# A change to a kernel

A Trainium2 kernel in raw Bass. Each change is traced through the code before it is run; then its result is given, and at the end why.

## The inputs

From the reference program:

~~~python
kernel_name = 'mk_perceiver_d1_seqx_r2_d00bf1'
~~~

The reference program's inputs, by name, type and shape:

~~~text
x: float32 [1, 512, 512]
ctx_1024: float32 [1, 8192, 512]
L0_xattn_Wq: float32 [512, 512]
L0_xattn_bq: float32 [512]
L0_xattn_Wk: float32 [512, 512]
L0_xattn_bk: float32 [512]
L0_xattn_Wv: float32 [512, 512]
L0_xattn_bv: float32 [512]
L0_xattn_Wo: float32 [512, 512]
L0_xattn_bo: float32 [512]
L0_attn_W_Q: float32 [512, 512]
L0_attn_W_K: float32 [512, 512]
L0_attn_W_V: float32 [512, 512]
L0_attn_W_O: float32 [512, 512]
L0_attn_q_ln_w: float32 [32]
L0_attn_q_ln_b: float32 [32]
L0_attn_k_ln_w: float32 [32]
L0_attn_k_ln_b: float32 [32]
L0_attn_sparse_W_V: float32 [16, 32, 128]
L0_attn_sparse_W_O: float32 [16, 128, 32]
L0_ffn_Wg: float32 [512, 8]
L0_ffn_W1: float32 [8, 512, 1024]
L0_ffn_b1: float32 [8, 1024]
L0_ffn_W2: float32 [8, 1024, 512]
L0_ffn_b2: float32 [8, 512]
~~~

## The kernel

This version passes the check below. Parts that the changes do not touch are left out, as marked.

~~~python
from contextlib import ExitStack
import concourse.bass as bass
from concourse import mybir
F32 = mybir.dt.float32
F32R = mybir.dt.float32r
BF16 = mybir.dt.bfloat16
U32 = mybir.dt.uint32
ALU = mybir.AluOpType
ACT = mybir.ActivationFunctionType
AX = mybir.AxisListType
P = 128
D = 512
DC = D // P
N = 512
NT = N // P
M = 8192
CH = 512
NCH = M // CH
KT = CH // P
H = 16
HD = D // H
HG = P // HD
G = H // HG
SCALE = HD ** -0.5
EPS = 1e-5
KEEP = 128
TOPM = 128
E = 8
FF = 1024
# ... lines 30 to 35 stand in the diff
ITEMS = ([("k", 0), ("k", 1)]
         + [item for m in range(BLOCKS - 1)
            for item in (("k", 2 * m + 2), ("k", 2 * m + 3), ("v", 2 * m), ("v", 2 * m + 1))]
# ... lines 39 to 42 left out
def f32(ap):
    return ap.bitcast(F32)
def allocators(nc, stack, tag):
    def sb(name, shape, dt=F32):
        return stack.enter_context(nc.sbuf_tensor(f"{tag}_{name}", shape, dt))
    def pb(name, shape, dt=F32):
        return stack.enter_context(nc.psum_tensor(f"{tag}_{name}", shape, dt))
    def sem(name):
        return stack.enter_context(nc.semaphore(f"{tag}_{name}"))
    return sb, pb, sem
def split_product(pe, out, a, b, last=True, first=True):
    n = len(a)
    for i in range(n):
        (ah, al), (bh, bl) = a[i], b[i]
        pe.matmul(out, ah, bh, start=(first and i == 0), stop=False)
        pe.matmul(out, ah, bl, start=False, stop=False)
        mm = pe.matmul(out, al, bh, start=False, stop=(last and i == n - 1))
    return mm
def split_chunk(pool, c, i):
# ... lines 62 to 64 left out
    if i >= RING:
        pool.wait_ge(c.s_out, 4 * (i - RING + 1))
    pool.tensor_copy(c.hi[b], raw[:, :, :]).then_inc(c.s_hi, 1)
# ... lines 68 to 75 stand in the diff
        std = sb("std", [P, NT])
        rstd = sb("rstd", [P, NT])
        h = sb("h", [P, NT, D])
        hT = sb("hT", [P, DC, N])
        tp = [pb(f"tp{i}", [P, N]) for i in range(2)]
        qp = [pb(f"qp{i}", [P, N]) for i in range(2)]
        x_in, wq_in, wk_in, wv_in, small_in = (sem(n) for n in ("x_in", "wq_in", "wk_in", "wv_in", "small_in"))
        s_const, s_ident = sem("const"), sem("ident")
        s_stats, s_var, s_std, s_rstd, s_h = sem("stats"), sem("var"), sem("std"), sem("rstd"), sem("h")
        s_tp, s_hT, s_q, s_qT, s_qhi, s_qlo, s_whi, s_wlo = (
            sem(n) for n in ("tp", "hT", "q", "qT", "qhi", "qlo", "whi", "wlo"))
        block = stack.enter_context(nc.Block())
        @block.sync
        def _(sp):
            def weights(name):
                return c.dram[name].rearrange("(k p) o -> p k o", p=P)
            sp.dma_start(c.x[:, :, :], c.dram["x"].rearrange("(t p) d -> p t d", p=P)).then_inc(x_in, 16)
            sp.dma_start(w_raw["wq"][:, :, :], weights("WqT")).then_inc(wq_in, 16)
            sp.dma_start(c.raw[0][:, :, :], c.dram["ctx"][0]).then_inc(c.ctx_in[0], 16)
            sp.dma_start(w_raw["wk"][:, :, :], weights("WkT")).then_inc(wk_in, 16)
            sp.dma_start(w_raw["wv"][:, :, :], weights("WvT")).then_inc(wv_in, 16)
            sp.wait_ge(c.s_lo, 1)
            sp.dma_start(c.raw[1][:, :, :], c.dram["ctx"][1]).then_inc(c.ctx_in[1], 16)
            sp.wait_ge(small_in, 64)
        @block.gpsimd
        def _(pool):
            pool.memset(c.ident[:, :], 0.0).then_inc(s_ident, 1)
            pool.wait_ge(s_ident, 1)
            pool.affine_select(out=c.ident[:, :], in_=c.ident[:, :], compare_op=ALU.not_equal, fill=1.0,
                               base=0, pattern=[[-1, P]], channel_multiplier=1).then_inc(s_ident, 1)
            pool.memset(c.ones[:, :], 1.0).then_inc(s_const, 1)
            pool.memset(c.one_row[:, :], 1.0).then_inc(s_const, 1)
            pool.wait_ge(s_const, 2)
            split_chunk(pool, c, 0)
            pool.wait_ge(s_whi, 2)
            pool.tensor_tensor(c.wv_lo[:, :, :], w_raw["wv"][:, :, :], f32(c.wv_hi[:, :, :]), ALU.subtract).then_inc(s_const, 1)
            split_chunk(pool, c, 1)
# ... lines 113 to 149 left out
        def _(pe):
            pe.wait_ge(s_ident, 2)
            pe.wait_ge(s_h, NT)
            for k in range(DC):
# ... lines 154 to 157 left out
                mm.then_inc(s_tp, 1)
            pe.wait_ge(wq_in, 16)
            pe.wait_ge(s_hT, DC)
            for g in range(G):
                if g >= 2:
                    pe.wait_ge(s_qT, g - 1)
                for k in range(DC):
                    mm = pe.matmul(qp[g % 2][:, :], w_raw["wq"][:, k, g * P:(g + 1) * P], hT[:, k, :],
# ... lines 166 to 169 left out
            for g in range(G):
                if g >= 2:
                    pe.wait_ge(c.k_lo_done, g - 1)
# ... lines 173 to 178 stand in the diff
    for t in range(NT):
        dve.wait_ge(s_stats, t + 1)
        dve.bn_aggr(mv[:, t, :], stats[:, t, :]).then_inc(s_stats, 1)
    dve.wait_ge(s_stats, 2 * NT)
    dve.tensor_scalar(std[:, :], mv[:, :, 1], EPS, None, ALU.add).then_inc(s_var, 1)
# ... lines 184 to 186 left out
    for t in range(NT):
        dve.tensor_scalar(h[:, t, :], x[:, t, :], mv[:, t, 0:1], rstd[:, t:t + 1],
                          ALU.subtract, ALU.mult).then_inc(s_h, 1)
def project_context(nc, c):
    STEPS = BLOCKS * PER_BLOCK
    AHEAD = 4
# ... lines 193 to 196 left out
    def count(kind, o):
# ... lines 198 to 207 left out
    with ExitStack() as stack:
        sb, pb, sem = allocators(nc, stack, "ctx")
        hi, lo, k_hi, k_lo, proj = c.hi, c.lo, c.k_hi, c.k_lo, c.proj
# ... lines 211 to 214 left out
        best = sb("best", [P, H * NT, BLOCKS])
        dif = pb("dif", [P, 2 * CH])
        tot = [pb(f"tot{i}", [P, 2 * CH]) for i in range(2)]
        s_out, k_hi_done, k_lo_done = c.s_out, c.k_hi_done, c.k_lo_done
        v_done, s_pair, s_dif, s_size, s_tot, s_max, s_best, s_stack = (
            sem(n) for n in ("v_done", "pair", "dif", "size", "tot", "max", "best", "stack"))
        k_hi_out = [[sem(f"k_hi_out{b}{w}") for w in range(2)] for b in range(2)]
        k_lo_out = [sem(f"k_lo_out{w}") for w in range(2)]
        v_out = [sem(f"v_out{w}") for w in range(2)]
        block = stack.enter_context(nc.Block())
        def place(i):
            m, r = divmod(i, PER_BLOCK)
            return m, r // (2 * NT), r // 2 % NT, r % 2
        @block.sync
        def _(sp):
            def load(i):
                sp.wait_ge(c.s_lo, i - 1)
                sp.dma_start(c.raw[i % 2][:, :, :], c.dram["ctx"][ITEMS[i][1]]).then_inc(c.ctx_in[i % 2], 16)
            load(2)
            for o in range(4 * len(ITEMS)):
                kind, n = ITEMS[o // 4]
                at = o % 4
# ... lines 237 to 241 left out
                if kind == "k":
                    sp.wait_ge(k_hi_done, count("k", o + 1))
# ... lines 244 to 276 left out
        def _(pe):
            def project(o, part):
                kind, n = ITEMS[o // 4]
                b, at, out = o // 4 % RING, o % 4, proj[o % 2][:, :]
# ... lines 281 to 289 left out
                if kind == "k":
                    first = [(c.wk_hi[:, k, cols], c.wk_lo[:, k, cols]) for k in ks]
# ... lines 292 to 378 left out
        src, dst = part[HD * j:HD * j + HD, :, :], stacks[HD * place:HD * place + HD, j::HG, :]
# ... lines 380 to 386 left out
    s_set, s_turned = sem("set"), sem("turned")
    @block.vector
    def _(dve):
        flat = best[:, :, :].rearrange("p h t -> p (h t)")
        parts = shift[:, MROW:].rearrange("p (i two) -> p i two", two=2)
        dve.memset(shift[:, 0:MROW], 0.0).then_inc(s_set, 1)
        dve.tensor_scalar(shift_hi[:, :], flat, -1.0, None, ALU.mult).then_inc(s_set, 1)
        dve.wait_ge(s_set, 2)
        dve.tensor_copy(parts[:, :, 0], f32(shift_hi[:, :])).then_inc(s_set, 1)
        dve.scalar_tensor_tensor(out=parts[:, :, 1], in0=flat, scalar=-1.0, in1=f32(shift_hi[:, :]),
                                 op0=ALU.mult, op1=ALU.subtract).then_inc(s_set, 1)
        for h in range(0, H, 2):
            dve.wait_ge(s_turned, h + 1)
            dve.tensor_copy(c.stacks[MROW:MROW + 2, h, :], rows[h % 4][MROW:MROW + 2, :]).then_inc(s_row[0], 1)
    @block.scalar
    def _(act):
        for h in range(1, H, 2):
            act.wait_ge(s_turned, h + 1)
            act.activation(c.stacks[MROW:MROW + 2, h, :], rows[h % 4][MROW:MROW + 2, :], ACT.Copy).then_inc(s_row[1], 1)
    @block.tensor
    def _(pe):
        pe.wait_ge(s_set, 4)
        for h in range(H):
            if h >= 4:
                pe.wait_ge(s_row[h % 2], h // 2 - 1)
            for t in range(NT):
                i = h * NT + t
                mm = pe.transpose(rows[h % 4][0:MROW + 2, t * P:(t + 1) * P], shift[:, 2 * i:2 * i + MROW + 2], c.ident[:, :])
            mm.then_inc(s_turned, 1)
        for half in range(2):
            pe.wait_ge(s_row[half], H // 2)
def attend_context(nc, c):
    CHUNKS = 3
    BODY = CHUNKS * KT
    TILES = NCH * KT
    LOOPS = NCH // CHUNKS
    REST = TILES - LOOPS * BODY
    RING = UNIT = BODY // 2
# ... lines 425 to 429 left out
    with ExitStack() as stack:
        sb, pb, sem = allocators(nc, stack, "att")
# ... lines 432 to 441 left out
        s_ones, s_sc, s_exp, s_pv, s_add, s_sum, s_whole = (
            sem(n) for n in ("ones", "sc", "exp", "pv", "add", "sum", "whole"))
# ... lines 444 to 447 left out
        block = stack.enter_context(nc.Block())
        rows = [sc[i // 2][:, i % 2 * N:i % 2 * N + N] for i in range(4)]
        maximum_rows(nc, block, c, sem, c.neg, shift, shift_hi, rows, s_row)
        @block.gpsimd
        def _(pool):
            for b in range(CHUNKS):
                pool.memset(f32(kst[b][MROW:MROW + 2, :, :]), 1.0).then_inc(s_ones, 1)
# ... lines 455 to 561 left out
        def _(dve):
            def add(g, i, u):
# ... lines 564 to 576 left out
            def normalise(g):
# ... lines 578 to 581 left out
                dve.tensor_tensor(c.aoT[:, g, :], whole[:, :], rs[:, :], ALU.mult).then_inc(s_norm, 1)
                dve.wait_ge(s_norm, g + 1)
                dve.tensor_scalar(c.aoT[:, g, :], c.aoT[:, g, :], c.bv[:, g:g + 1], None, ALU.add).then_inc(s_out, 1)
            for g in range(G):
# ... lines 586 to 589 left out
                with dve.Fori(1, LOOPS) as i:
                    for u in range(BODY):
                        add(g, i, u)
                for u in range(TILES - REST, TILES):
                    add(g, 0, u)
                dve.wait_ge(s_pv, TILES * (g + 1))
                if g:
                    dve.wait_ge(s_norm, g)
# ... lines 598 to 611 stand in the diff
            sem(n) for n in ("mm", "x", "stats", "var", "std", "h", "tp", "hT"))
        block = stack.enter_context(nc.Block())
        @block.tensor
        def _(pe):
            pe.wait_ge(w_in, 16)
            for t in range(NT):
                if bias is not None:
                    pe.matmul(acc[t][:, :], c.one_row[:, :], bias, start=True, stop=False)
                for k in range(DC):
                    mm = pe.matmul(acc[t][:, :], srcT[:, k, t * P:(t + 1) * P], w[:, k, :],
# ... lines 622 to 627 left out
            mm.then_inc(s_tp, 1)
# ... lines 629 to 650 left out
        def _(act):
            for t in range(NT):
                act.wait_ge(s_var, t + 1)
                act.activation(std[:, t:t + 1], std[:, t:t + 1], ACT.Sqrt).then_inc(s_std, 1)
            act.wait_ge(s_tp, 1)
            for k in range(DC // 2, DC):
                act.activation(hT[:, k, :], tp[:, k, :], ACT.Copy).then_inc(s_hT, 1)
            act.wait_ge(s_hT, DC // 2)
# ... lines 659 to 664 left out
def self_projections(nc, c):
    with ExitStack() as stack:
        sb, pb, sem = allocators(nc, stack, "sp")
        total = sb("total", [P, NT * H])
        mean = sb("mean", [P, NT * H])
        spread = sb("spread", [P, NT * H])
# ... lines 671 to 675 left out
        hi = sb("hi", [P, G, N], F32R)
# ... lines 677 to 680 left out
        s_raw, s_cen, s_sq, s_var, s_std, s_nrm, s_tp, s_full, s_hi, s_lo, s_v, s_val, s_ones = (
            sem(n) for n in ("raw", "cen", "sq", "var", "std", "nrm", "tp", "full", "hi", "lo", "v", "val", "ones"))
        s_copy_act, s_copy_dve, s_copy_dma = sem("copy_act"), sem("copy_dve"), sem("copy_dma")
        s_step = sem("step")
        block = stack.enter_context(nc.Block())
# ... lines 686 to 688 left out
        def wide(ap):
            return ap[:, :].unsqueeze(2).broadcast_to([P, NT * H, HD])
        @block.sync
        def _(sp):
            for n, (stacks, second_hi, _, _) in enumerate(KINDS):
                sp.wait_ge(s_hi, G * (n + 1))
                stack_copies(sp, stacks, f32(hi[:, :, :]), second_hi, s_copy_dma)
            sp.wait_ge(s_copy_dma, 16 * 2 * HG)
# ... lines 697 to 729 left out
            def step(instruction):
                nonlocal steps
                steps += 1
                instruction.then_inc(s_step, 1)
                dve.wait_ge(s_step, steps)
# ... lines 735 to 807 left out
        def _(pool):
            pool.memset(f32(c.skst[MROW:MROW + 2, :, :]), 1.0).then_inc(s_ones, 1)
            pool.wait_ge(s_ones, 1)
def self_attend(nc, c):
    STEPS = HG * NT
    LEAD = STEPS + NT
    with ExitStack() as stack:
        sb, pb, sem = allocators(nc, stack, "sa")
# ... lines 816 to 820 left out
        rows = pb("rows", [P, N])
# ... lines 822 to 824 left out
        s_full, s_max, s_set, s_hi, s_parts, s_t, s_row, s_sc, s_exp, s_pv, s_rs, s_out = (
            sem(n) for n in ("full", "max", "set", "hi", "parts", "t", "row", "sc", "exp", "pv", "rs", "out"))
        block = stack.enter_context(nc.Block())
        @block.tensor
        def _(pe):
# ... lines 830 to 849 left out
            def weighted(T):
# ... lines 851 to 858 left out
                for j in range(HG):
                    at = slice(HD * j, HD * j + HD)
# ... lines 861 to 894 left out
        def _(dve):
            parts = shift[:, MROW:].rearrange("p (i two) -> p i two", two=2)
            dve.memset(shift[:, 0:MROW], 0.0).then_inc(s_set, 1)
            def normalise(g):
# ... lines 899 to 903 left out
                dve.tensor_tensor(c.aoT[:, g, :], o[:, :], rs[:, :], ALU.mult).then_inc(s_out, 1)
            for h in range(H):
                for i in range(NT * h, NT * h + NT):
                    dve.wait_ge(s_full, i + 1)
                    dve.tensor_reduce(c.neg[:, h, i % NT:i % NT + 1], full[i % 2][:, :], AX.X, ALU.max).then_inc(s_max, 1)
                at = slice(NT * h, NT * h + NT)
                best = c.neg[:, h, :]
                dve.wait_ge(s_max, NT * (h + 1))
                dve.tensor_scalar(shift_hi[:, at], best, -1.0, None, ALU.mult).then_inc(s_hi, 1)
                dve.wait_ge(s_hi, h + 1)
                dve.tensor_copy(parts[:, at, 0], f32(shift_hi[:, at])).then_inc(s_parts, 1)
                dve.scalar_tensor_tensor(out=parts[:, at, 1], in0=best, scalar=-1.0, in1=f32(shift_hi[:, at]),
                                         op0=ALU.mult, op1=ALU.subtract).then_inc(s_parts, 1)
                if h % HG == 2 and h // HG >= 2:
                    normalise(h // HG - 2)
            for g in (G - 2, G - 1):
                normalise(g)
            dve.wait_ge(s_out, G)
# ... lines 922 to 929 stand in the diff
        bo = sb("bo", [P, HG, HD])
        flat = sb("flat", [P, G, N])
        z = sb("z", [P, 2, N])
        left = sb("left", [P, 2, N])
        top = sb("top", [P, 2, 8])
        zs = sb("zs", [P, 2, N])
        zp = [pb(f"zp{i}", [P, N]) for i in range(2)]
        yp = [pb(f"yp{g}", [P, N]) for g in range(G)]
# ... lines 938 to 943 stand in the diff
            dst = flat[HD * i:HD * i + HD, :, :].rearrange("d b (t g j) -> d b t g j", g=G, j=HG)[:, :, :, :, j]
            src = c.aoT[HD * j:HD * j + HD, :, :].rearrange("d g (b i t) -> d b i t g", i=HG, t=rows_per_block)[:, :, i, :, :]
            return dst, src
        @block.sync
        def _(sp):
            for j in range(HG):
# ... lines 950 to 960 stand in the diff
                pool.tensor_copy(bo[rows, :, :], om[rows, :].unsqueeze(1).broadcast_to([64, HG, HD])).then_inc(s_bo, 1)
                pool.wait_ge(s_bo, 3 * half + 1)
                pool.affine_select(out=bo[rows, :, :], in_=bo[rows, :, :], compare_op=ALU.is_ge, fill=0.0, base=0,
                                   pattern=[[-H, HG], [0, HD]], channel_multiplier=1).then_inc(s_bo, 1)
                pool.wait_ge(s_bo, 3 * half + 2)
                pool.affine_select(out=bo[rows, :, :], in_=bo[rows, :, :], compare_op=ALU.is_ge, fill=0.0, base=H - 1,
                                   pattern=[[H, HG], [0, HD]], channel_multiplier=-1).then_inc(s_bo, 1)
            pool.wait_ge(s_bo, 6)
        @block.vector
        def _(dve):
            dve.wait_ge(w_in, 16 * 3 * HG)
            dve.tensor_reduce(vm[:, :], wv[:, :, :], AX.X, ALU.add).then_inc(s_vm, 1)
            dve.tensor_reduce(om[:, :], wo[:, :, :], AX.X, ALU.add).then_inc(s_om, 1)
            dve.wait_ge(s_om, 1)
            dve.tensor_scalar(om[:, :], om[:, :], 1.0 / TOPM, None, ALU.mult).then_inc(s_om, 1)
            dve.wait_ge(s_vm, 1)
            dve.wait_ge(s_zero, 1)
            for j in range(HG):
                rows = slice(HD * j, HD * j + HD)
# ... lines 980 to 1004 left out
        def _(pe):
# ... lines 1006 to 1013 left out
            for g in range(G):
                pe.wait_ge(s_zs, g // 2 + 1)
                rows = slice(64 * (g % 2), 64 * (g % 2) + 64)
                pe.matmul(yp[g][:, :], bo[rows, :, :].rearrange("p j d -> p (j d)"), zs[rows, g // 2, :],
                          start=True, stop=True).then_inc(s_y, 1)
        @block.scalar
        def _(act):
            for j in range(HG // 2):
# ... lines 1022 to 1028 stand in the diff
                act.wait_ge(s_y, g + 1)
                act.activation(c.yT[:, g, :], yp[g][:, :], ACT.Copy).then_inc(s_yT, 1)
            act.wait_ge(s_yT, G)
def route(nc, c):
    with ExitStack() as stack:
        sb, pb, sem = allocators(nc, stack, "rt")
# ... lines 1035 to 1040 stand in the diff
        ri = sb("ri", [P, NT])
        prob = sb("prob", [P, NT, E])
# ... lines 1043 to 1059 stand in the diff
            sp.dma_start(wg[:, :, :], c.dram["Wg"].rearrange("(k p) e -> p k e", p=P)).then_inc(w_in, 16)
            sp.dma_start(b2[:, :], c.dram["b2"]).then_inc(w_in, 16)
            sp.dma_start(c.b1[:, :, :], c.dram["b1"]).then_inc(w_in, 16)
            sp.wait_ge(w_in, 48)
# ... lines 1064 to 1070 stand in the diff
            for t in range(NT):
# ... lines 1072 to 1087 stand in the diff
            act.activation(scT[:, :], tp[0:E, :], ACT.Copy).then_inc(s_scT, 1)
        @block.vector
        def _(dve):
            steps = 0
            def step(instruction):
                nonlocal steps
                steps += 1
                instruction.then_inc(s_step, 1)
# ... lines 1096 to 1103 stand in the diff
            dve.wait_ge(s_exp, 1)
            step(dve.tensor_reduce(su[:, :], ex[:, :, :], AX.X, ALU.add))
            step(dve.reciprocal(ri[:, :], su[:, :]))
            step(dve.tensor_tensor(prob[:, :, :], ex[:, :, :], wide(ri[:, :]), ALU.mult))
            for t in range(NT):
# ... lines 1109 to 1229 stand in the diff
        c.ident = sb("ident", [P, P])
        c.ones = sb("ones", [P, HD])
        c.one_row = sb("one_row", [1, P])
        c.x = sb("x", [P, NT, D])
        c.hT = sb("hT", [P, DC, N])
        c.bq, c.bk, c.bv = sb("bq", [P, DC]), sb("bk", [P, DC]), sb("bv", [P, DC])
        c.bo = sb("bo", [1, D])
        c.neg = sb("neg", [P, H, NT])
        c.stacks = sb("stacks", [P, H, N], F32R)
        with ExitStack() as first:
            sb, pb, sem = allocators(nc, first, "f")
# ... lines 1241 to 1252 left out
                sem(n) for n in ("hi", "lo", "out", "k_hi_done", "k_lo_done"))
            prepare(nc, c)
            project_context(nc, c)
        with ExitStack() as own:
            sb, pb, sem = allocators(nc, own, "o")
            c.swoT = sb("swoT", [P, DC, D])
            c.aoT = sb("aoT", [P, G, N])
            c.yT = sb("yT", [P, G, N])
            c.wo_in, c.sq_in, c.sk_in, c.sv_in, c.so_in, c.aff_in = (
                sem(n) for n in ("wo_in", "sq_in", "sk_in", "sv_in", "so_in", "aff_in"))
            with ExitStack() as attention:
                sb, pb, sem = allocators(nc, attention, "a")
                c.swqT, c.swkT, c.swvT = (sb(n, [P, DC, D]) for n in ("swqT", "swkT", "swvT"))
                c.aff = sb("aff", [P, 4])
                c.woT = sb("woT", [P, DC, D])
                attend_context(nc, c)
                add_and_normalise(nc, c, "xo", c.aoT, c.woT, c.wo_in, c.hT, bias=c.bo[:, :])
                c.skst = sb("skst", [STK + 2, H, N], F32R)
                c.sval = sb("sval", [P, NT, D])
                self_projections(nc, c)
# ... lines 1273 to 1288 stand in the diff
    import numpy as _np
    import concourse.bacc as _bacc
    from concourse import mybir as _mybir
# ... lines 1292 to 1311 left out
    dram = {n: nc.dram_tensor(f"in_{n}", v.shape, _mybir.dt.from_np(v.dtype), kind="ExternalInput").ap()
            for n, v in arrays.items()}
    dram["out"] = nc.dram_tensor("out_0", (N, D), F32, kind="ExternalOutput").ap()
# ... lines 1315 to 1317 left out
~~~

## The check

Each version is built for the chip and then run in the instruction-level simulator with its race detector on. The run must end, and the outputs must be finite and agree with the reference within bounds. A version can fail by a data race, a semaphore race, a deadlock, NaN or inf, wrong values, a read of memory that it has not written, or a refusal by the build. The simulator fills memory that was never written with NaN and refuses most reads of bytes that still belong to an earlier tile.

## Change 1, to the kernel above

~~~diff
--- before.py
+++ after.py
@@ -30,6 +30,9 @@
 FC = FF // P
 NEG = -3.0e38
 STK = 3 * HD
+SPILL = 7
+AHEAD = 3
+XIN = 4
 RING = 3
 BLOCKS = NCH // 2
 PER_BLOCK = G * NT * 2
@@ -68,8 +71,12 @@
     pool.wait_ge(c.s_hi, i + 1)
     pool.tensor_tensor(c.lo[b], raw[:, :, :], f32(c.hi[b]), ALU.subtract).then_inc(c.s_lo, 1)
 def prepare(nc, c):
+    used = []
     with ExitStack() as stack:
-        sb, pb, sem = allocators(nc, stack, "prep")
+        sb, pb, _ = allocators(nc, stack, "prep")
+        def sem(name):
+            used.append(nc.alloc_semaphore(name=f"prep_{name}"))
+            return used[-1]
         w_raw = {n: sb(f"{n}_raw", [P, DC, D]) for n in ("wq", "wk", "wv")}
         stats = sb("stats", [P, NT, 6])
         mv = sb("mv", [P, NT, 2])
@@ -173,6 +180,7 @@
                 split_product(pe, c.proj[g % 2][:, :],
                               [(c.wk_hi[:, k, g * P:(g + 1) * P], c.wk_lo[:, k, g * P:(g + 1) * P]) for k in range(DC)],
                               [(c.hi[0][:, k, :], c.lo[0][:, k, :]) for k in range(DC)]).then_inc(c.s_out, 1)
+    nc.clear_and_free_semaphores(used)
 def layer_norm(dve, x, h, stats, mv, std, rstd, s_stats, s_var, s_std, s_rstd, s_h):
     for t in range(NT):
         dve.bn_stats(stats[:, t, :], x[:, t, :]).then_inc(s_stats, 1)
@@ -598,14 +606,14 @@
                 dve.tensor_copy(whole[:, :], o[:, :]).then_inc(s_whole, 1)
             normalise(G - 1)
             dve.wait_ge(s_out, G)
-def add_and_normalise(nc, c, name, srcT, w, w_in, hT, bias=None):
+def add_and_normalise(nc, c, name, srcT, w, w_in, hT, bias=None, h=None):
     with ExitStack() as stack:
         sb, pb, sem = allocators(nc, stack, name)
         stats = sb("stats", [P, NT, 6])
         mv = sb("mv", [P, NT, 2])
         std = sb("std", [P, NT])
         rstd = sb("rstd", [P, NT])
-        h = sb("h", [P, NT, D])
+        h = sb("h", [P, NT, D]) if h is None else h
         acc = [pb(f"acc{t}", [P, D]) for t in range(NT)]
         tp = pb("tp", [P, DC, N])
         s_mm, s_x, s_stats, s_var, s_std, s_h, s_tp, s_hT = (
@@ -922,8 +930,9 @@
 def sparse_mix(nc, c):
     with ExitStack() as stack:
         sb, pb, sem = allocators(nc, stack, "mix")
-        wv = c.raw1[:, 0:H * TOPM // FF, :].rearrange("p k (h m) -> p (k h) m", m=TOPM)
-        wo = c.raw2[:, 0:HD * TOPM // D, :].rearrange("p k (d m) -> p (k d) m", m=TOPM)
+        wv = c.w1[AHEAD - 1][:, 0:H * TOPM // FF, :].rearrange("p k (h m) -> p (k h) m", m=TOPM)
+        wo = c.w2[AHEAD - 1][:, 0:HD * TOPM // D, :].rearrange("p k (d m) -> p (k d) m", m=TOPM)
+        blank = sb("blank", [P, D])
         vm = sb("vm", [P, H])
         om = sb("om", [P, HD])
         bv = sb("bv", [P, HG * H])
@@ -938,6 +947,7 @@
         w_in, s_zero, s_vm, s_om, s_bv, s_bo, s_zp, s_z, s_zs, s_y, s_yT = (
             sem(n) for n in ("w_in", "zero", "vm", "om", "bv", "bo", "zp", "z", "zs", "y", "yT"))
         s_top, s_left, s_flat_act, s_flat_dve = sem("top"), sem("left"), sem("flat_act"), sem("flat_dve")
+        s_blank, s_wiped = sem("blank"), sem("wiped")
         block = stack.enter_context(nc.Block())
         def regroup(j, i):
             rows_per_block = N // H
@@ -950,11 +960,20 @@
                 sp.dma_start(wv[HD * j:HD * j + HD, :, :], c.dram["spVT"]).then_inc(w_in, 16)
             for j in range(2 * HG):
                 sp.dma_start(wo[H * j:H * j + H, :, :], c.dram["spOT"]).then_inc(w_in, 16)
-            sp.wait_ge(s_vm, 1)
-            sp.wait_ge(s_om, 1)
+            for e in range(AHEAD):
+                if e == AHEAD - 1:
+                    sp.wait_ge(s_vm, 1)
+                    sp.wait_ge(s_om, 1)
+                sp.dma_start(c.w1[e][:, :, :], c.dram["W1"][e].rearrange("(k p) f -> p k f", p=P)).then_inc(c.in1[e], 16)
+                sp.dma_start(c.w2[e][:, :, :], c.dram["W2"][e].rearrange("(k p) d -> p k d", p=P)).then_inc(c.in2[e], 16)
+            sp.wait_ge(s_blank, 1)
+            sp.dma_start(c.rows_dram.rearrange("(n p) d -> p n d", p=P),
+                         blank[:, :].unsqueeze(1).broadcast_to([P, E + SPILL, D])).then_inc(s_wiped, 16)
+            sp.wait_ge(s_wiped, 16)
         @block.gpsimd
         def _(pool):
             pool.memset(bv[:, :], 0.0).then_inc(s_zero, 1)
+            pool.memset(blank[:, :], 0.0).then_inc(s_blank, 1)
             pool.wait_ge(s_om, 2)
             for half in range(2):
                 rows = slice(64 * half, 64 * half + 64)
@@ -1022,7 +1041,6 @@
                 for i in range(HG):
                     dst, src = regroup(j, i)
                     act.activation(dst, src, ACT.Copy).then_inc(s_flat_act, 1)
-        first_expert(nc, c, block)
         @block.scalar
         def _(act):
             for g in range(G):
@@ -1035,6 +1053,9 @@
         wg = sb("wg", [P, DC, E])
         b2 = sb("b2", [E, D])
         iota = sb("iota", [P, E])
+        turn = sb("turn", [P, SPILL])
+        earlier = sb("earlier", [P, P])
+        every = sb("every", [P, P])
         big = sb("big", [P, NT])
         ex = sb("ex", [P, NT, E])
         su = sb("su", [P, NT])
@@ -1043,17 +1064,29 @@
         top = sb("top", [P, NT, 8])
         idx = sb("idx", [P, NT, 8], U32)
         idf = sb("idf", [P, NT, 8])
-        m1 = sb("m1", [P, NT, E])
-        m2 = sb("m2", [P, NT, E])
+        pick = [sb(f"pick{k}", [P, NT, E]) for k in range(2)]
+        mask = sb("mask", [P, NT, E])
+        score = sb("score", [P, NT, E])
         two = sb("two", [P, NT])
         rt = sb("rt", [P, NT])
         scT = sb("scT", [E, N])
+        more = [sb(f"more{k}", [P, E]) for k in range(3)]
+        upto = [sb(f"upto{k}", [P, E]) for k in range(2)]
+        move = sb("move", [P, E])
+        late = sb("late", [P, NT, E])
+        place = sb("place", [P, NT, E])
+        mine = sb("mine", [P, NT, E])
+        slot = sb("slot", [P, 2, NT])
+        passed = sb("passed", [P, SPILL, E])
+        owner = sb("owner", [P, SPILL])
         lg = pb("lg", [P, NT, E])
+        rank = pb("rank", [P, NT, E])
+        count = pb("count", [P, E])
         tp = pb("tp", [P, N])
         ac = [pb(f"ac{t}", [P, D]) for t in range(NT)]
-        w_in, s_lg, s_step, s_exp, s_iota, s_score, s_tp, s_scT, s_ac, s_hi = (
-            sem(n) for n in ("w_in", "lg", "step", "exp", "iota", "score", "tp", "scT", "ac", "hi"))
-        s_sub = sem("sub")
+        w_in, s_lg, s_step, s_exp, s_set, s_mask, s_rank, s_score, s_tp, s_scT, s_ac = (
+            sem(n) for n in ("w_in", "lg", "step", "exp", "set", "mask", "rank", "score", "tp", "scT", "ac"))
+        s_sub, s_slot, s_owner, s_spread = sem("sub"), sem("slot"), sem("owner"), sem("spread")
         block = stack.enter_context(nc.Block())
         @block.sync
         def _(sp):
@@ -1064,7 +1097,20 @@
         @block.gpsimd
         def _(pool):
             pool.iota(iota[:, :], pattern=[[1, E]], base=0, channel_multiplier=0,
-                      allow_small_or_imprecise_dtypes=True).then_inc(s_iota, 1)
+                      allow_small_or_imprecise_dtypes=True).then_inc(s_set, 1)
+            pool.iota(turn[:, :], pattern=[[1, SPILL]], base=0, channel_multiplier=0,
+                      allow_small_or_imprecise_dtypes=True).then_inc(s_set, 1)
+            pool.memset(every[:, :], 1.0).then_inc(s_set, 1)
+            pool.wait_ge(s_set, 3)
+            pool.affine_select(out=earlier[:, :], in_=every[:, :], compare_op=ALU.is_gt, fill=0.0,
+                               base=0, pattern=[[1, P]], channel_multiplier=-1).then_inc(s_set, 1)
+            pool.wait_ge(s_set, 4)
+            for k in range(2):
+                pool.wait_ge(s_slot, k + 1)
+                for t in range(NT):
+                    pool.indirect_dma_start(out=c.rows_dram, out_offset=bass.IndirectOffsetOnAxis(ap=c.slot[:, NT * k + t:NT * k + t + 1], axis=0),
+                                            in_=c.h[:, t, :], in_offset=None).then_inc(s_spread, 16)
+            pool.wait_ge(s_spread, 16 * 2 * NT)
         @block.tensor
         def _(pe):
             pe.wait_ge(w_in, 48)
@@ -1072,16 +1118,24 @@
                 for k in range(DC):
                     mm = pe.matmul(lg[:, t, :], c.hT[:, k, t * P:(t + 1) * P], wg[:, k, :], start=(k == 0), stop=(k == DC - 1))
             mm.then_inc(s_lg, 1)
+            pe.wait_ge(s_set, 4)
+            pe.wait_ge(s_mask, 1)
+            for t in range(NT):
+                pe.matmul(count[:, :], every[:, :], mask[:, t, :], start=(t == 0), stop=(t == NT - 1)).then_inc(s_rank, 1)
+            for t in range(NT):
+                for u in range(t):
+                    pe.matmul(rank[:, t, :], every[:, :], mask[:, u, :], start=(u == 0), stop=False)
+                mm = pe.matmul(rank[:, t, :], earlier[:, :], mask[:, t, :], start=(t == 0), stop=True)
+            mm.then_inc(s_rank, 1)
             pe.wait_ge(s_score, 1)
             for t in range(NT):
-                mm = pe.transpose(tp[0:E, t * P:(t + 1) * P], c.score[:, t, :], c.ident[:, :])
+                mm = pe.transpose(tp[0:E, t * P:(t + 1) * P], score[:, t, :], c.ident[:, :])
             mm.then_inc(s_tp, 1)
             pe.wait_ge(s_scT, 1)
             for t in range(NT):
                 pe.matmul(ac[t][:, :], scT[:, t * P:(t + 1) * P], b2[:, :], start=True, stop=True).then_inc(s_ac, 1)
         @block.scalar
         def _(act):
-            act.activation(c.hT_hi[:, :, :], c.hT[:, :, :], ACT.Copy).then_inc(s_hi, 1)
             act.wait_ge(s_sub, 1)
             act.activation(ex[:, :, :], ex[:, :, :], ACT.Exp).then_inc(s_exp, 1)
             act.wait_ge(s_tp, 1)
@@ -1096,8 +1150,8 @@
                 dve.wait_ge(s_step, steps)
             def wide(ap, n=E):
                 return ap.unsqueeze(2).broadcast_to([P, NT, n])
-            dve.wait_ge(s_hi, 1)
-            step(dve.tensor_tensor(c.hT_lo[:, :, :], c.hT[:, :, :], f32(c.hT_hi[:, :, :]), ALU.subtract))
+            def tall(ap):
+                return ap.unsqueeze(1).broadcast_to([P, NT, E])
             dve.wait_ge(s_lg, 1)
             step(dve.tensor_reduce(big[:, :], lg[:, :, :], AX.X, ALU.max))
             dve.tensor_tensor(ex[:, :, :], lg[:, :, :], wide(big[:, :]), ALU.subtract).then_inc(s_sub, 1)
@@ -1109,121 +1163,218 @@
                 step(dve.max(out=top[:, t, :], in_=prob[:, t, :]))
                 step(dve.max_index(out=idx[:, t, :], in_max=top[:, t, :], in_values=prob[:, t, :]))
             step(dve.tensor_copy(idf[:, :, :], idx[:, :, :]))
-            dve.wait_ge(s_iota, 1)
-            number = iota[:, :].unsqueeze(1).broadcast_to([P, NT, E])
-            step(dve.tensor_tensor(m1[:, :, :], number, wide(idf[:, :, 0]), ALU.is_equal))
-            step(dve.tensor_tensor(m2[:, :, :], number, wide(idf[:, :, 1]), ALU.is_equal))
-            step(dve.tensor_tensor(m1[:, :, :], m1[:, :, :], m2[:, :, :], ALU.add))
+            dve.wait_ge(s_set, 4)
+            for k in range(2):
+                step(dve.tensor_tensor(pick[k][:, :, :], tall(iota[:, :]), wide(idf[:, :, k]), ALU.is_equal))
+            dve.tensor_tensor(mask[:, :, :], pick[0][:, :, :], pick[1][:, :, :], ALU.add).then_inc(s_mask, 1)
             step(dve.tensor_tensor(two[:, :], top[:, :, 0], top[:, :, 1], ALU.add))
             step(dve.reciprocal(rt[:, :], two[:, :]))
-            step(dve.tensor_tensor(m2[:, :, :], prob[:, :, :], m1[:, :, :], ALU.mult))
-            dve.tensor_tensor(c.score[:, :, :], m2[:, :, :], wide(rt[:, :]), ALU.mult).then_inc(s_score, 1)
+            for k in range(2):
+                step(dve.tensor_tensor(c.share[:, k, :], top[:, :, k], rt[:, :], ALU.mult))
+            dve.wait_ge(s_mask, 1)
+            step(dve.tensor_tensor(mine[:, :, :], prob[:, :, :], mask[:, :, :], ALU.mult))
+            dve.tensor_tensor(score[:, :, :], mine[:, :, :], wide(rt[:, :]), ALU.mult).then_inc(s_score, 1)
+            dve.wait_ge(s_rank, NT)
+            for k in range(3):
+                step(dve.tensor_scalar(more[k][:, :], count[:, :], 128.0 * (k + 1), None, ALU.is_gt))
+            step(dve.tensor_tensor(more[0][:, :], more[0][:, :], more[1][:, :], ALU.add))
+            step(dve.tensor_tensor(more[0][:, :], more[0][:, :], more[2][:, :], ALU.add))
+            src = more[0]
+            for n, by in enumerate((1, 2, 4)):
+                dst = upto[n % 2]
+                step(dve.tensor_copy(dst[:, 0:by], src[:, 0:by]))
+                step(dve.tensor_tensor(dst[:, by:E], src[:, by:E], src[:, 0:E - by], ALU.add))
+                src = dst
+            step(dve.tensor_tensor(move[:, :], src[:, :], more[0][:, :], ALU.subtract))
+            step(dve.tensor_tensor(move[:, :], move[:, :], iota[:, :], ALU.subtract))
+            step(dve.tensor_scalar(move[:, :], move[:, :], 128.0, 128.0 * (E - 1), ALU.mult, ALU.add))
+            dve.wait_ge(s_rank, NT + 1)
+            step(dve.tensor_scalar(late[:, :, :], rank[:, :, :], 128.0, None, ALU.is_ge))
+            step(dve.tensor_tensor(late[:, :, :], late[:, :, :], tall(move[:, :]), ALU.mult))
+            step(dve.tensor_tensor(place[:, :, :], rank[:, :, :], late[:, :, :], ALU.add))
+            step(dve.scalar_tensor_tensor(out=place[:, :, :], in0=tall(iota[:, :]), scalar=128.0, in1=place[:, :, :],
+                                          op0=ALU.mult, op1=ALU.add))
+            for k in range(2):
+                step(dve.tensor_tensor(mine[:, :, :], pick[k][:, :, :], place[:, :, :], ALU.mult))
+                step(dve.tensor_reduce(slot[:, k, :], mine[:, :, :], AX.X, ALU.add))
+                dve.tensor_copy(c.slot[:, NT * k:NT * k + NT], slot[:, k, :]).then_inc(s_slot, 1)
+            step(dve.tensor_tensor(passed[:, :, :], turn[:, :].unsqueeze(2).broadcast_to([P, SPILL, E]),
+                                   src[:, :].unsqueeze(1).broadcast_to([P, SPILL, E]), ALU.is_ge))
+            step(dve.tensor_reduce(owner[:, :], passed[:, :, :], AX.X, ALU.add))
+            dve.tensor_scalar(c.owner[:, :], owner[:, :], E - 1.0, None, ALU.min).then_inc(s_owner, 1)
             for t in range(NT):
                 dve.wait_ge(s_ac, t + 1)
                 step(dve.tensor_tensor(c.x[:, t, :], ac[t][:, :], c.x[:, t, :], ALU.add))
-def first_expert(nc, c, block):
-    @block.sync
-    def _(sp):
-        sp.dma_start(c.raw1[:, :, :], c.dram["W1"][0].rearrange("(k p) f -> p k f", p=P)).then_inc(c.in1, 16)
-        sp.dma_start(c.raw2[:, :, :], c.dram["W2"][0].rearrange("(k p) d -> p k d", p=P)).then_inc(c.in2, 16)
-    @block.scalar
-    def _(act):
-        act.wait_ge(c.in1, 16)
-        act.activation(c.w1_hi[:, :, :], c.raw1[:, :, :], ACT.Copy).then_inc(c.s_hi1, 1)
-        act.wait_ge(c.in2, 16)
-        act.activation(c.w2_hi[:, :, :], c.raw2[:, :, :], ACT.Copy).then_inc(c.s_hi2, 1)
-    @block.gpsimd
-    def _(pool):
-        pool.wait_ge(c.s_hi1, 1)
-        pool.tensor_tensor(c.w1_lo[:, :, :], c.raw1[:, :, :], f32(c.w1_hi[:, :, :]), ALU.subtract).then_inc(c.s_lo1, 1)
-        pool.wait_ge(c.s_hi2, 1)
-        pool.tensor_tensor(c.w2_lo[:, :, :], c.raw2[:, :, :], f32(c.w2_hi[:, :, :]), ALU.subtract).then_inc(c.s_lo2, 1)
+            dve.wait_ge(s_owner, 1)
+            dve.wait_ge(s_slot, 2)
 def experts(nc, c):
-    PRIME = 8
-    HALF = 4
+    TILES = E + SPILL
     with ExitStack() as stack:
         sb, pb, sem = allocators(nc, stack, "ex")
-        raw1, raw2, w1_hi, w1_lo, w2_hi, w2_lo = c.raw1, c.raw2, c.w1_hi, c.w1_lo, c.w2_hi, c.w2_lo
-        in1, in2, s_hi1, s_lo1, s_hi2, s_lo2 = c.in1, c.in2, c.s_hi1, c.s_lo1, c.s_hi2, c.s_lo2
-        hid = sb("hid", [P, 2, N])
-        hid_hi, hid_lo = c.stacks[:, 0:FC, :], c.stacks[:, FC:2 * FC, :]
-        hp = [pb(f"hp{i}", [P, N]) for i in range(HALF)]
-        yp = [pb(f"yp{t}", [P, D]) for t in range(NT)]
-        s_hp, s_hid, s_hh, s_hl, s_yp, s_acc = (sem(n) for n in ("hp", "hid", "hh", "hl", "yp", "acc"))
-        s_done = sem("done")
+        w1, w2 = c.w1, c.w2
+        room = f32(c.stacks[:, :, :])
+        xin = [room[:, b, :] for b in range(XIN)]
+        gy = room[:, XIN:XIN + 2 * NT, :]
+        xT = [sb(f"xT{b}", [P, DC, P]) for b in range(2)]
+        hs = [sb(f"hs{b}", [P, FF]) for b in range(2)]
+        hidT = [sb(f"hidT{b}", [P, FC, P]) for b in range(2)]
+        ysb = [sb(f"ysb{b}", [P, D]) for b in range(2)]
+        hp = [pb(f"hp{i}", [P, 512]) for i in range(2)]
+        yp = [pb(f"yp{i}", [P, D]) for i in range(2)]
+        tx = pb("tx", [P, DC, P])
+        th = [pb(f"th{i}", [P, FC // 2, P]) for i in range(2)]
+        x_in = [sem(f"x_in{b}") for b in range(XIN)]
+        y_out = [sem(f"y_out{b}") for b in range(2)]
+        s_tx, s_xT, s_hp, s_hs, s_th, s_hid, s_yp, s_y = (
+            sem(n) for n in ("tx", "xT", "hp", "hs", "th", "hid", "yp", "y"))
+        g_in = [sem(f"g_in{t}") for t in range(NT)]
+        s_x, s_done = sem("x"), sem("done")
         block = stack.enter_context(nc.Block())
         @block.sync
         def _(sp):
-            with sp.Fori(1, E) as e:
-                sp.wait_ge(s_lo1, e)
-                sp.dma_start(raw1[:, :, :], c.dram["W1"][e].rearrange("(k p) f -> p k f", p=P)).then_inc(in1, 16)
-                sp.wait_ge(s_lo2, e)
-                sp.dma_start(raw2[:, :, :], c.dram["W2"][e].rearrange("(k p) d -> p k d", p=P)).then_inc(in2, 16)
-            sp.wait_ge(s_acc, NT * E + PRIME)
-            sp.dma_start(c.dram["out"].rearrange("(t p) d -> p t d", p=P), c.x[:, :, :]).then_inc(s_done, 16)
-            sp.wait_ge(s_done, 16)
+            def rows(tau):
+                if tau >= XIN:
+                    sp.wait_ge(s_tx, tau - XIN + 1)
+                sp.dma_start(xin[tau % XIN], c.rows_dram[tau * P:tau * P + P, :]).then_inc(x_in[tau % XIN], 16)
+            def store(tau):
+                sp.wait_ge(s_y, tau + 1)
+                sp.dma_start(c.back_dram[tau * P:tau * P + P, :], ysb[tau % 2][:, :]).then_inc(y_out[tau % 2], 16)
+            for tau in range(XIN):
+                rows(tau)
+            for tau in range(AHEAD, TILES + 1):
+                if tau < TILES:
+                    b = tau % AHEAD
+                    if tau < E:
+                        first, second = c.dram["W1"][tau], c.dram["W2"][tau]
+                    else:
+                        e = sp.value_load(c.owner[0:1, tau - E:tau - E + 1], min_val=0, max_val=E - 1)
+                        first = c.dram["W1"][bass.ds(e, 1)].rearrange("one r f -> (one r) f")
+                        second = c.dram["W2"][bass.ds(e, 1)].rearrange("one r f -> (one r) f")
+                    sp.wait_ge(s_hp, 2 * (tau - AHEAD + 1))
+                    sp.dma_start(w1[b][:, :, :], first.rearrange("(k p) f -> p k f", p=P)).then_inc(c.in1[b], 16)
+                    if tau >= XIN:
+                        rows(tau)
+                    sp.wait_ge(s_yp, tau - AHEAD + 1)
+                    sp.dma_start(w2[b][:, :, :], second.rearrange("(k p) d -> p k d", p=P)).then_inc(c.in2[b], 16)
+                    store(tau - AHEAD)
+            for tau in range(TILES - AHEAD, TILES):
+                store(tau)
+            for b in range(2):
+                sp.wait_ge(y_out[b], 16 * ((TILES + 1 - b) // 2))
+            for t in range(NT):
+                sp.wait_ge(s_x, 2 * t + 2)
+                sp.dma_start(c.dram["out"][t * P:t * P + P, :], c.x[:, t, :]).then_inc(s_done, 16)
+            sp.wait_ge(s_done, 16 * NT)
         @block.gpsimd
         def _(pool):
-            with pool.Fori(1, E) as e:
-                pool.wait_ge(s_hi1, e + 1)
-                pool.tensor_tensor(w1_lo[:, :, :], raw1[:, :, :], f32(w1_hi[:, :, :]), ALU.subtract).then_inc(s_lo1, 1)
-                pool.wait_ge(s_hi2, e + 1)
-                pool.tensor_tensor(w2_lo[:, :, :], raw2[:, :, :], f32(w2_hi[:, :, :]), ALU.subtract).then_inc(s_lo2, 1)
+            for b in range(2):
+                pool.wait_ge(y_out[b], 16 * ((TILES + 1 - b) // 2))
+            for t in range(NT):
+                for k in range(2):
+                    pool.indirect_dma_start(out=gy[:, 2 * t + k, :], out_offset=None, in_=c.back_dram,
+                                            in_offset=bass.IndirectOffsetOnAxis(ap=c.slot[:, NT * k + t:NT * k + t + 1], axis=0)
+                                            ).then_inc(g_in[t], 16)
+            for t in range(NT):
+                pool.wait_ge(g_in[t], 32)
         @block.tensor
         def _(pe):
-            pe.sem_inc(s_hp, PRIME)
-            pe.sem_inc(s_yp, PRIME)
-            with pe.Fori(0, E) as e:
-                pe.wait_ge(s_lo1, e + 1)
+            def turn_rows(tau):
+                pe.wait_ge(x_in[tau % XIN], 16 * (tau // XIN + 1))
+                if tau:
+                    pe.wait_ge(s_xT, tau)
+                for k in range(DC):
+                    mm = pe.transpose(tx[:, k, :], xin[tau % XIN][:, k * P:(k + 1) * P], c.ident[:, :])
+                mm.then_inc(s_tx, 1)
+            def hidden(tau):
+                b = tau % AHEAD
+                pe.wait_ge(c.in1[b], 16 * (tau // AHEAD + 1))
+                pe.wait_ge(s_xT, tau + 1)
+                for half in range(2):
+                    if tau:
+                        pe.wait_ge(s_hs, 2 * (tau - 1) + half + 1)
+                    for k in range(DC):
+                        mm = pe.matmul(hp[half][:, :], xT[tau % 2][:, k, :], w1[b][:, k, 512 * half:512 * half + 512],
+                                       start=(k == 0), stop=(k == DC - 1))
+                    mm.then_inc(s_hp, 1)
+            def turn_hidden(tau):
+                for half in range(2):
+                    pe.wait_ge(s_hs, 2 * tau + half + 1)
+                    if tau:
+                        pe.wait_ge(s_hid, FC * (tau - 1) + FC // 2 * (half + 1))
+                    for f in range(FC // 2):
+                        at = (FC // 2 * half + f) * P
+                        mm = pe.transpose(th[half][:, f, :], hs[tau % 2][:, at:at + P], c.ident[:, :])
+                    mm.then_inc(s_th, 1)
+            def outward(tau):
+                b = tau % AHEAD
+                pe.wait_ge(c.in2[b], 16 * (tau // AHEAD + 1))
+                pe.wait_ge(s_hid, FC * (tau + 1))
+                if tau >= 2:
+                    pe.wait_ge(s_y, tau - 1)
                 for f in range(FC):
-                    pe.wait_ge(s_hid, FC * e + f - HALF + 1 + PRIME)
-                    split_product(pe, hp[f % HALF][:, :],
-                                  [(w1_hi[:, k, f * P:(f + 1) * P], w1_lo[:, k, f * P:(f + 1) * P]) for k in range(DC)],
-                                  [(c.hT_hi[:, k, :], c.hT_lo[:, k, :]) for k in range(DC)]).then_inc(s_hp, 1)
-                pe.wait_ge(s_lo2, e + 1)
-                pe.wait_ge(s_hl, FC * e + FC + PRIME)
-                for t in range(NT):
-                    pe.wait_ge(s_acc, NT * (e - 1) + t + 1 + PRIME)
-                    split_product(pe, yp[t][:, :],
-                                  [(hid_hi[:, f, t * P:(t + 1) * P], hid_lo[:, f, t * P:(t + 1) * P]) for f in range(FC)],
-                                  [(w2_hi[:, f, :], w2_lo[:, f, :]) for f in range(FC)]).then_inc(s_yp, 1)
+                    mm = pe.matmul(yp[tau % 2][:, :], hidT[tau % 2][:, f, :], w2[b][:, f, :], start=(f == 0), stop=(f == FC - 1))
+                mm.then_inc(s_yp, 1)
+            turn_rows(0)
+            for tau in range(TILES):
+                hidden(tau)
+                if tau + 1 < TILES:
+                    turn_rows(tau + 1)
+                if tau:
+                    outward(tau - 1)
+                turn_hidden(tau)
+            outward(TILES - 1)
         @block.scalar
         def _(act):
-            act.sem_inc(s_hid, PRIME)
-            def hidden(e, b1):
+            for tau in range(TILES):
+                for half in range(2):
+                    act.wait_ge(s_hp, 2 * tau + half + 1)
+                    if tau >= 2:
+                        act.wait_ge(s_th, 2 * (tau - 2) + half + 1)
+                    act.activation(hs[tau % 2][:, 512 * half:512 * half + 512], hp[half][:, :], ACT.Copy).then_inc(s_hs, 1)
+                if tau < E:
+                    b1 = c.b1[:, :, tau:tau + 1]
+                else:
+                    e = act.value_load(c.owner[0:1, tau - E:tau - E + 1], min_val=0, max_val=E - 1)
+                    b1 = c.b1[:, :, bass.ds(e, 1)]
+                if tau >= 2:
+                    act.wait_ge(s_yp, tau - 1)
                 for f in range(FC):
-                    act.wait_ge(s_hp, FC * e + f + 1 + PRIME)
-                    act.wait_ge(s_hl, FC * e + f - 2 + 1 + PRIME)
-                    act.activation(hid[:, f % 2, :], hp[f % HALF][:, :], ACT.Relu, bias=b1[:, f, :]).then_inc(s_hid, 1)
-            hidden(0, c.b1[:, :, 0:1])
-            with act.Fori(1, E) as e:
-                act.wait_ge(in1, 16 * e + 16)
-                act.wait_ge(s_hp, FC * e + PRIME)
-                act.activation(w1_hi[:, :, :], raw1[:, :, :], ACT.Copy).then_inc(s_hi1, 1)
-                act.wait_ge(in2, 16 * e + 16)
-                act.wait_ge(s_yp, NT * e + PRIME)
-                act.activation(w2_hi[:, :, :], raw2[:, :, :], ACT.Copy).then_inc(s_hi2, 1)
-                hidden(e, c.b1[:, :, bass.ds(e, 1)])
+                    half, at = divmod(f, FC // 2)
+                    if at == 0:
+                        act.wait_ge(s_th, 2 * tau + half + 1)
+                    act.activation(hidT[tau % 2][:, f, :], th[half][:, at, :], ACT.Relu, bias=b1[:, f, :]).then_inc(s_hid, 1)
         @block.vector
         def _(dve):
-            dve.sem_inc(s_hl, PRIME)
-            dve.sem_inc(s_acc, PRIME)
-            with dve.Fori(0, E) as e:
-                dve.wait_ge(s_yp, NT * e + PRIME)
-                for f in range(FC):
-                    dve.wait_ge(s_hid, FC * e + f + 1 + PRIME)
-                    dve.tensor_copy(hid_hi[:, f, :], hid[:, f % 2, :]).then_inc(s_hh, 1)
-                    dve.wait_ge(s_hh, FC * e + f + 1)
-                    dve.tensor_tensor(hid_lo[:, f, :], hid[:, f % 2, :], f32(hid_hi[:, f, :]), ALU.subtract).then_inc(s_hl, 1)
-                for t in range(NT):
-                    dve.wait_ge(s_yp, NT * e + t + 1 + PRIME)
-                    dve.wait_ge(s_acc, NT * (e - 1) + t + 1 + PRIME)
-                    dve.scalar_tensor_tensor(out=c.x[:, t, :], in0=yp[t][:, :], scalar=c.score[:, t, bass.ds(e, 1)],
-                                             in1=c.x[:, t, :], op0=ALU.mult, op1=ALU.add).then_inc(s_acc, 1)
+            def take_rows(tau):
+                dve.wait_ge(s_tx, tau + 1)
+                if tau >= 2:
+                    dve.wait_ge(s_hp, 2 * (tau - 1))
+                dve.tensor_copy(xT[tau % 2][:, :, :], tx[:, :, :]).then_inc(s_xT, 1)
+            def take_out(tau):
+                dve.wait_ge(s_yp, tau + 1)
+                if tau >= 2:
+                    dve.wait_ge(y_out[tau % 2], 16 * (tau // 2))
+                dve.tensor_copy(ysb[tau % 2][:, :], yp[tau % 2][:, :]).then_inc(s_y, 1)
+            take_rows(0)
+            for tau in range(TILES):
+                if tau + 1 < TILES:
+                    take_rows(tau + 1)
+                if tau:
+                    take_out(tau - 1)
+            take_out(TILES - 1)
+            for t in range(NT):
+                dve.wait_ge(g_in[t], 32)
+                for k in range(2):
+                    if k:
+                        dve.wait_ge(s_x, 2 * t + 1)
+                    dve.scalar_tensor_tensor(out=c.x[:, t, :], in0=gy[:, 2 * t + k, :], scalar=c.share[:, k, t:t + 1],
+                                             in1=c.x[:, t, :], op0=ALU.mult, op1=ALU.add).then_inc(s_x, 1)
 def perceiver_layer(nc, dram):
     c = Ctx()
     c.dram = dram
     c.k_dram = nc.dram_tensor("keys_scratch", [NCH, G, 2, P, CH], F32).ap()
+    c.rows_dram = nc.dram_tensor("rows_scratch", [(E + SPILL) * P, D], F32).ap()
+    c.back_dram = nc.dram_tensor("back_scratch", [(E + SPILL) * P, D], F32).ap()
     c.v_dram = nc.dram_tensor("values_scratch", [NCH, G, P, KT, P], F32).ap()
     with ExitStack() as whole:
         sb, pb, sem = allocators(nc, whole, "g")
@@ -1273,16 +1424,17 @@
                 self_attend(nc, c)
             with ExitStack() as ffn:
                 sb, pb, sem = allocators(nc, ffn, "m")
-                c.raw1, c.raw2 = sb("raw1", [P, DC, FF]), sb("raw2", [P, FC, D])
-                c.w1_hi, c.w1_lo = sb("w1_hi", [P, DC, FF], F32R), sb("w1_lo", [P, DC, FF], F32R)
-                c.w2_hi, c.w2_lo = sb("w2_hi", [P, FC, D], F32R), sb("w2_lo", [P, FC, D], F32R)
-                c.in1, c.in2, c.s_hi1, c.s_lo1, c.s_hi2, c.s_lo2 = (
-                    sem(n) for n in ("in1", "in2", "hi1", "lo1", "hi2", "lo2"))
+                c.w1 = [sb(f"w1_{b}", [P, DC, FF]) for b in range(AHEAD)]
+                c.w2 = [sb(f"w2_{b}", [P, FC, D]) for b in range(AHEAD)]
+                c.in1 = [sem(f"in1_{b}") for b in range(AHEAD)]
+                c.in2 = [sem(f"in2_{b}") for b in range(AHEAD)]
                 sparse_mix(nc, c)
-                add_and_normalise(nc, c, "so", c.yT, c.swoT, c.so_in, c.hT)
-                c.hT_hi, c.hT_lo = sb("hT_hi", [P, DC, N], F32R), sb("hT_lo", [P, DC, N], F32R)
-                c.score = sb("score", [P, NT, E])
+                c.h = sb("h", [P, NT, D])
+                add_and_normalise(nc, c, "so", c.yT, c.swoT, c.so_in, c.hT, h=c.h)
                 c.b1 = sb("b1", [P, FC, E])
+                c.slot = sb("slot", [P, 2 * NT], U32)
+                c.owner = sb("owner", [P, SPILL], U32)
+                c.share = sb("share", [P, 2, NT])
                 route(nc, c)
                 experts(nc, c)
 def kernel(**inputs):
~~~

### Trace

1. Hunks in order.
- Constants SPILL=7, AHEAD=3, XIN=4.
- `prepare`: semaphores come from `nc.alloc_semaphore` and are cleared and freed after the `with`.
- `add_and_normalise`: optional `h`.
- `sparse_mix`: wv/wo alias `c.w1[2]`/`c.w2[2]`; three weight prefetches; `blank` wipes `rows_dram`.
- `route`: PSUM `rank` and `count`, new masks, `c.slot`, `c.owner`, `c.share`, scatter.
- `first_expert` and the hi/lo buffers are removed.
- `experts`: rewritten as 15 unrolled row tiles, then gather and weighted sum.
- `perceiver_layer`: two scratch DRAM tensors, new allocations.

2. Semaphores of `prepare`. `nc.clear_and_free_semaphores(used)` stands after the ExitStack, so after the Block has closed. Could a DMA increment still be pending? `small_in` is waited by `sp.wait_ge(small_in, 64)` and `wq_in` by PE. The waits on x_in, wk_in and wv_in are in omitted lines, but `w_raw` is consumed to give `s_whi`. Could the next block use a freed number before the clear runs? Whether the call carries its own ordering is not printed, and the Trainium skill does not say. This remains a risk.

3. Mix prefetch. wv lies in `w1[2]`: H*TOPM = 2048 floats, k = 2 of 4. wo lies in `w2[2]`: 4096 floats, k = 8 of 8. Can e=2 overwrite them early? `sp.wait_ge(s_vm, 1)` and `sp.wait_ge(s_om, 1)` precede it, and both are increments of the reducing instructions. Loads e=0 and 1 touch other buffers. None is waited in this block, but the tensors outlive it and the PE later waits `c.in1[b]` at 16.

4. Wipe. Pool writes `blank`, and SP waits `s_blank` and then `s_wiped` 16. The destination is 15*128 rows; the source repeats with step 0, which is allowed for a source. The scatter is in a later block.

5. `c.h` is written by the layer norm of "so", and hT is its transpose, with no affine in the printed lines. Rows of `c.h` therefore equal the old expert input.

6. Rank arithmetic. `earlier` keeps 1 where free - partition > 0, so as lhsT it sums p < i. For t=3, three `every` products plus one `earlier` give the rank over all earlier tokens. Each group in the `rank` bank closes before the next start=True; the PSUM page says that clears bits and not data, so earlier columns survive. `count` increments s_rank four times and `rank` once: waits NT and NT+1 match.

7. Banks: lg, rank, count, tp and four ac make eight. The DVE reads `count` while the PE writes `rank`; these are separate tensors, and with one bank each no collision occurs. A packing without bank padding would put the 2 KiB tp and ac across banks, which one matmul output may not do.

8. Spill placement. `more` is 0 to 3 per expert, since a count is at most 512. The sum of extras is at most (1024-7)/128, so 7, which equals SPILL. The scan by 1, 2, 4 ends in upto[0] as an inclusive prefix; each stage writes the buffer it does not read. move = 128*(exclusive - e + 7), so rank 128 lands at 128*(8 + exclusive). The highest tile is 14, in bounds. `owner` counts the experts whose prefix is ≤ turn and is clamped at 7. Values are exact in fp32.

9. DVE hazards in `route`. `mine` is read by the score product, which increments only s_score, and is overwritten later after many waited steps. That is write-after-read on one engine, and the waits on `s_step` between the two, met by increments of DVE instructions issued after the score product, cover the earlier read. `mask` is waited by `s_mask`. `slot[:, 0]` is read by the copy while the k=1 reduce writes `slot[:, 1]`.

10. Does route stall? PE needs s_mask, then s_score; DVE posts both before waiting on s_rank. PE posts ranks before waiting for score. Pool waits for s_slot 1 and 2, which DVE posts without needing Pool beyond s_set 4. No cycle.

11. Scatter. Eight indirect DMAs write different rows of `rows_dram` with nothing ordering them. Slots are unique by construction, within one DMA and across them, so no bytes overlap. A detector that took the whole tensor would object; that is a residual risk. `s_spread` is waited only at the total, 128.

12. Space in `experts`. Globals: 512+128+512+8192+8192+48+2048+256+32768 = 52656. Own: 24576, total 77232. Weights: 98304, total 175536. h, b1, slot, owner, share: 8192+256+32+28+32, total 184076. xT 4096, hs 8192, hidT 8192, ysb 4096: total 208652. Usable is about 208 KiB, so about 4,200 bytes remain. PSUM: 2+2+1+2 = 7 banks.

13. Buffers in `experts`, tau=0, 2, 14.
- xin: rows(4) waits s_tx 1, and PE took x_in before that.
- tx: turn_rows(n) waits s_xT n.
- xT: take_rows(2) waits s_hp 2, which is both halves of hidden(0); take_rows(14) waits 26, hidden(12).
- hp: waits s_hs 2(tau-1)+half+1.
- hs: tau=2 waits s_th half+1.
- th: waits s_hid 8(tau-1)+4(half+1).
- hidT: tau=2 waits s_yp 1.
- yp: outward(2) waits s_y 1.
- ysb: take_out(2) waits y_out[0] 16.

Each names the last reader.

14. Deadlock? SP at tau=3 waits s_hp 2, s_yp 1, s_y 1. PE iteration 1 does hidden(1), turn_rows(2), outward(0), none needing SP's tau=3. PE iteration 3 needs in1[0] at 32, already issued; turn_rows(4) there needs rows(4), which SP issues after s_hp 4 and store(0). DVE take_out(0) follows take_rows(2), which needs turn_rows(2), issued before outward(0). A middle trip has the same offsets. At the end SP stores 0..11 inside the `if` and 12..14 afterwards, so y_out reaches 128 and 112, equal to 16*8 and 16*7.

15. Weight buffers: w1[b] for tau waits s_hp 2*(tau-2), hidden(tau-3) complete; w2 waits s_yp tau-2. Two loads never fill one semaphore at once, because PE consumed the earlier one.

16. Dynamic expert: `c.owner` is written in route, whose block ends after `dve.wait_ge(s_owner, 1)`. SP and ACT each load their own value, bounded 0..7. Slices by `bass.ds` have the extra dim folded away; c.b1 with `bass.ds` was used before.

17. Gather. Pool waits both y_out totals, then writes stacks slots 4..11, disjoint from xin 0..3. g_in[t] is waited at 32, both DMAs. The two c.x updates are ordered by s_x 2t+1, and the store waits 2t+2. Unfilled rows are zero, so they give finite results that are never gathered.

18. Nothing printed fails. The riskiest new access is the scatter into `rows_dram` and its read by `xin`, closed by `pool.wait_ge(s_spread, 16 * 2 * NT)`; the unseen order after the semaphore clear is the main doubt. The forecast is a pass, with a semaphore race the likeliest alternative.

Verdict before the run: it passes the check (chance of passing: 70 in 100).

### Result

The version failed with a semaphore race.

~~~text
SemaphoreRace: SP (I-285) increments semaphore 115:ctx_k_hi_out00 from 0 to 16 but is not ordered after Pool (I-278), which cleared it: on hardware the increment may land before that and be discarded.
~~~

## Trying a fix

Step 2 named this doubt. SP (I-285) raises 115:ctx_k_hi_out00 unordered after Pool's clear (I-278); nc.clear_and_free_semaphores(used) likely freed that number. Every engine must wait for the clear, on a semaphore allocated before the freeing, so that stale counts cannot satisfy it.

~~~diff
--- before.py
+++ after.py
@@ -181,5 +181,14 @@
                               [(c.wk_hi[:, k, g * P:(g + 1) * P], c.wk_lo[:, k, g * P:(g + 1) * P]) for k in range(DC)],
                               [(c.hi[0][:, k, :], c.lo[0][:, k, :]) for k in range(DC)]).then_inc(c.s_out, 1)
-    nc.clear_and_free_semaphores(used)
+    with nc.semaphore("prep_cleared") as cleared:
+        nc.clear_and_free_semaphores(used)
+        with nc.Block() as block:
+            @block.gpsimd
+            def _(pool):
+                pool.sem_inc(cleared, 1)
+            for side in (block.sync, block.tensor, block.vector, block.scalar):
+                @side
+                def _(engine):
+                    engine.wait_ge(cleared, 1)
 def layer_norm(dve, x, h, stats, mv, std, rstd, s_stats, s_var, s_std, s_rstd, s_h):
     for t in range(NT):
~~~

Pool raises cleared after its clear, and the other four engines wait for 1 before project_context, so each later increment of a reused number follows the clear. The patch takes one more semaphore and no memory. The small block cannot stall, since Pool waits for nothing in it. The remaining risk is a fault in the rewritten route or experts that this early stop hid, chiefly the eight scatters or the dynamic loads. Chance of passing: 76 in 100.

The patched version passed the check.

The pass confirms that the patch, the small block with its waits on `cleared`, closes the race; the patched version was not run on a chip. The patch cures the fault and gives up one semaphore number and any overlap of their later work with the clear. "Every engine must wait for the clear" is too wide: of the later work, only uses of the reused numbers have to be ordered after the clear. The waits were not tested one by one.

## Why change 1 failed

A freed number may be raised again only by an increment that is ordered after the clear. The message gives that rule for a chip, where an early increment may be discarded. The only printed call that clears semaphores is `nc.clear_and_free_semaphores(used)`, and ordering the other engines after it removed the race.

Entering a new `nc.Block()` evidently orders nothing after a clear that stands before it. This is inferred from the message and from the pass with the handshake; the builder's code is not printed. SP's first waits in `project_context` could be met without the clear: `load(2)` waits `c.s_lo` at 1, which `split_chunk(pool, c, 0)` in `prepare` supplies. The store that raises `ctx_k_hi_out00` stands in left-out lines. The wait printed before it, `sp.wait_ge(k_hi_done, count("k", o + 1))`, is on a semaphore that the clear does not touch.

Before the change the `prep_` semaphores came from `allocators`, and no printed line of `prepare` cleared and freed them by hand.

A chip would be exposed too. The Trainium skill's architecture overview has the engines running independently and synchronising only through semaphores. A wait on a discarded count would then never be met (not run).

The trace in hindsight. Step 2 asked the right question, whether the next block could "use a freed number before the clear runs", and left it open. Step 18 called it the main doubt and still forecast a pass.

Step 2 placed the call after `prepare`'s block but did not set it against what follows: the allocators of `project_context` draw new numbers next, with no printed wait between. Tracing SP's first increments in that block back to Pool would have shown no printed edge from the clear.

The recounts of 208652 bytes, the seven PSUM banks and the spill bound of 7 hold, as do the tile waits of steps 13 to 15.

To carry over. When a change clears and frees semaphores between blocks, check whether the next block's allocations can take the same numbers, and look for something that orders each engine's first use of a reused number after the clear. Without it, make the engines that use those numbers wait for the clear on a semaphore allocated before the freeing, or allocate the next block's semaphores before freeing. The second way leaves the same check to be made for whichever later block takes the freed numbers.
